# Three-deep score pipeline in the fast attention branch, with the output and turn banks moved and the PE and Vector schedules re-timed

A Trainium2 kernel in raw Bass, reviewed for correctness before it was run.

## The reference

~~~python
import numpy as np
import jax
import jax.numpy as jnp
def _softmax(x, axis=-1):
    return jax.nn.softmax(x, axis=axis)
def _gelu(x):
    return jax.nn.gelu(x, approximate=True)
def _silu(x):
    return jax.nn.silu(x)
def _sigmoid(x):
    return jax.nn.sigmoid(x)
def _layernorm(x, axis=-1, eps=1e-05):
    m = jnp.mean(x, axis=axis, keepdims=True)
    v = jnp.var(x, axis=axis, keepdims=True)
    return (x - m) / jnp.sqrt(v + eps)
def _scatter_add(tgt, idx, src, axis=0):
    return tgt.at[idx].add(src)
def _segment_sum(src, seg, n):
    return jax.ops.segment_sum(src, seg, n)
kernel_name = 'mk_prb_d1_jaxref_r8_c1e1c4'
def setup_inputs(seed: int=0):
    np.random.seed(seed)
    _w = jnp.asarray
    def _L0_attn_setup():
        import jax, jax.numpy as jnp
        import numpy as np
        D_MODEL = 128
        N_HEADS = 16
        HEAD_DIM = D_MODEL // N_HEADS
        D_LATENT = 32
        LAMBDA_DECAY = 0.01
        TIME_STEP = 0.01
        CLAMP = 10000.0
        def _reference_tuple_inner(x, Wq, Wk, Wv, Wo, W_down_kv, W_up_k, W_up_v):
            B, S, _ = x.shape
            q = x @ Wq
            k = x @ Wk
            v = x @ Wv
            latent_kv = (k + v) @ W_down_kv
            k_rec = latent_kv @ W_up_k
            v_rec = latent_kv @ W_up_v
            def heads(t):
                return t.reshape(B, S, N_HEADS, HEAD_DIM).transpose(0, 2, 1, 3)
            qh, kh, vh = (heads(q), heads(k_rec), heads(v_rec))
            scale = 1.0 / (jnp.sqrt(jnp.float32(D_MODEL)) + 1e-08)
            scores = jnp.einsum('bhqd,bhkd->bhqk', qh, kh) * scale
            scores = jnp.clip(jnp.nan_to_num(scores, nan=-1000000000.0), -CLAMP, CLAMP)
            idx = jnp.arange(S, dtype=jnp.float32)
            decay = jnp.exp(-LAMBDA_DECAY * TIME_STEP * jnp.abs(idx[:, None] - idx[None, :]))
            scores = scores * decay[None, None, :, :]
            scores = jnp.clip(jnp.nan_to_num(scores, nan=-1000000000.0), -CLAMP, CLAMP)
            attn = jax.nn.softmax(scores, axis=-1)
            out = jnp.einsum('bhqk,bhkd->bhqd', attn, vh)
            out = out.transpose(0, 2, 1, 3).reshape(B, S, D_MODEL)
            return (out @ Wo, latent_kv)
        key = jax.random.key(seed)
        ks = jax.random.split(key, 8)
        B, S = (2, 256)
        def w(k, i, o):
            return jax.random.normal(k, (i, o), dtype=jnp.float32) * 0.02
        return {'x': jax.random.normal(ks[0], (B, S, D_MODEL), dtype=jnp.float32), 'Wq': w(ks[1], D_MODEL, D_MODEL), 'Wk': w(ks[2], D_MODEL, D_MODEL), 'Wv': w(ks[3], D_MODEL, D_MODEL), 'Wo': w(ks[4], D_MODEL, D_MODEL), 'W_down_kv': w(ks[5], D_MODEL, D_LATENT), 'W_up_k': w(ks[6], D_LATENT, D_MODEL), 'W_up_v': w(ks[7], D_LATENT, D_MODEL)}
    _L0_attn_in = _L0_attn_setup()
    def _L0_ffn_setup():
        import jax, jax.numpy as jnp
        import numpy as np
        E = 8
        TOP_K = 2
        H = 128
        F = 512
        LN_EPS = 1e-12
        key = jax.random.key(seed)
        ks = jax.random.split(key, 9)
        s = lambda k, shape, scale: jax.random.normal(k, shape, dtype=jnp.float32) * scale
        return {'hidden_states': s(ks[0], (4, 256, H), 1.0), 'Wr': s(ks[1], (E, H), 0.02), 'br': jnp.zeros((E,), jnp.float32), 'W1': s(ks[2], (E, F, H), 0.02), 'b1': jnp.zeros((E, F), jnp.float32), 'W2': s(ks[3], (E, H, F), 0.02), 'b2': jnp.zeros((E, H), jnp.float32), 'ln_w': jnp.ones((H,), jnp.float32), 'ln_b': jnp.zeros((H,), jnp.float32)}
    _L0_ffn_in = _L0_ffn_setup()
    _d = {'L0_attn_x': _L0_attn_in['x'], 'L0_attn_Wq': _L0_attn_in['Wq'], 'L0_attn_Wk': _L0_attn_in['Wk'], 'L0_attn_Wv': _L0_attn_in['Wv'], 'L0_attn_Wo': _L0_attn_in['Wo'], 'L0_attn_W_down_kv': _L0_attn_in['W_down_kv'], 'L0_attn_W_up_k': _L0_attn_in['W_up_k'], 'L0_attn_W_up_v': _L0_attn_in['W_up_v'], 'L0_ffn_Wr': _L0_ffn_in['Wr'], 'L0_ffn_br': _L0_ffn_in['br'], 'L0_ffn_W1': _L0_ffn_in['W1'], 'L0_ffn_b1': _L0_ffn_in['b1'], 'L0_ffn_W2': _L0_ffn_in['W2'], 'L0_ffn_b2': _L0_ffn_in['b2'], 'L0_ffn_ln_w': _L0_ffn_in['ln_w'], 'L0_ffn_ln_b': _L0_ffn_in['ln_b']}
    _x0 = _d['L0_attn_x']
    _d['L0_attn_x'] = jax.random.normal(jax.random.fold_in(jax.random.key(seed), 1), (4, 512, 128), dtype=_x0.dtype)
    del _x0
    return _d
def reference(L0_attn_x, L0_attn_Wq, L0_attn_Wk, L0_attn_Wv, L0_attn_Wo, L0_attn_W_down_kv, L0_attn_W_up_k, L0_attn_W_up_v, L0_ffn_Wr, L0_ffn_br, L0_ffn_W1, L0_ffn_b1, L0_ffn_W2, L0_ffn_b2, L0_ffn_ln_w, L0_ffn_ln_b):
    def _L0_attn_ref(x, Wq, Wk, Wv, Wo, W_down_kv, W_up_k, W_up_v):
        import jax, jax.numpy as jnp
        import numpy as np
        D_MODEL = 128
        N_HEADS = 16
        HEAD_DIM = D_MODEL // N_HEADS
        D_LATENT = 32
        LAMBDA_DECAY = 0.01
        TIME_STEP = 0.01
        CLAMP = 10000.0
        def _reference_tuple_inner(x, Wq, Wk, Wv, Wo, W_down_kv, W_up_k, W_up_v):
            B, S, _ = x.shape
            q = x @ Wq
            k = x @ Wk
            v = x @ Wv
            latent_kv = (k + v) @ W_down_kv
            k_rec = latent_kv @ W_up_k
            v_rec = latent_kv @ W_up_v
            def heads(t):
                return t.reshape(B, S, N_HEADS, HEAD_DIM).transpose(0, 2, 1, 3)
            qh, kh, vh = (heads(q), heads(k_rec), heads(v_rec))
            scale = 1.0 / (jnp.sqrt(jnp.float32(D_MODEL)) + 1e-08)
            scores = jnp.einsum('bhqd,bhkd->bhqk', qh, kh) * scale
            scores = jnp.clip(jnp.nan_to_num(scores, nan=-1000000000.0), -CLAMP, CLAMP)
            idx = jnp.arange(S, dtype=jnp.float32)
            decay = jnp.exp(-LAMBDA_DECAY * TIME_STEP * jnp.abs(idx[:, None] - idx[None, :]))
            scores = scores * decay[None, None, :, :]
            scores = jnp.clip(jnp.nan_to_num(scores, nan=-1000000000.0), -CLAMP, CLAMP)
            attn = jax.nn.softmax(scores, axis=-1)
            out = jnp.einsum('bhqk,bhkd->bhqd', attn, vh)
            out = out.transpose(0, 2, 1, 3).reshape(B, S, D_MODEL)
            return (out @ Wo, latent_kv)
        return _reference_tuple_inner(x, Wq, Wk, Wv, Wo, W_down_kv, W_up_k, W_up_v)[0]
    def _L0_ffn_ref(hidden_states, Wr, br, W1, b1, W2, b2, ln_w, ln_b):
        import jax, jax.numpy as jnp
        import numpy as np
        E = 8
        TOP_K = 2
        H = 128
        F = 512
        LN_EPS = 1e-12
        bsz, seqlen, h = hidden_states.shape
        x = hidden_states.reshape(-1, h)
        logits = x @ Wr.T + br
        topk_vals, topk_idx = jax.lax.top_k(logits, TOP_K)
        topk_w = jax.nn.softmax(topk_vals, axis=-1)
        out = jnp.zeros_like(x)
        for e in range(E):
            cw = jnp.sum(topk_w * (topk_idx == e), axis=-1)
            y = jax.nn.gelu(x @ W1[e].T + b1[e], approximate=False) @ W2[e].T + b2[e]
            out = out + cw[:, None] * y
        z = out + x
        mu = jnp.mean(z, axis=-1, keepdims=True)
        var = jnp.mean(jnp.square(z - mu), axis=-1, keepdims=True)
        z = (z - mu) * jax.lax.rsqrt(var + LN_EPS) * ln_w + ln_b
        return z.reshape(bsz, seqlen, h)
    x = L0_attn_x
    xn = _layernorm(x, axis=-1)
    x = x + _L0_attn_ref(xn, L0_attn_Wq, L0_attn_Wk, L0_attn_Wv, L0_attn_Wo, L0_attn_W_down_kv, L0_attn_W_up_k, L0_attn_W_up_v) + _L0_ffn_ref(xn, L0_ffn_Wr, L0_ffn_br, L0_ffn_W1, L0_ffn_b1, L0_ffn_W2, L0_ffn_b2, L0_ffn_ln_w, L0_ffn_ln_b)
    return x
_drawn_inputs = setup_inputs
def setup_inputs(seed=0):
    import zlib
    import numpy as np
    out = dict(_drawn_inputs(seed))
    spreads = {'L0_ffn_br': (0.0, 0.1),
     'L0_ffn_b1': (0.0, 0.8),
     'L0_ffn_b2': (0.0, 0.511),
     'L0_ffn_ln_w': (1.0, 0.2),
     'L0_ffn_ln_b': (0.0, 0.323)}
    factors = {'L0_attn_Wq': 8.0,
     'L0_attn_Wk': 8.0,
     'L0_attn_Wv': 8.0,
     'L0_attn_Wo': 8.0,
     'L0_attn_W_down_kv': 8.0,
     'L0_attn_W_up_k': 8.0,
     'L0_attn_W_up_v': 8.0,
     'L0_ffn_W1': 2.927,
     'L0_ffn_W2': 2.674}
    for name, (base, spread) in spreads.items():
        noise = np.random.default_rng([zlib.crc32(name.encode()), seed]).standard_normal(out[name].shape)
        drawn = base * np.exp(spread * noise) if base else spread * noise
        out[name] = jnp.asarray(drawn.astype(out[name].dtype))
    for name, factor in factors.items():
        out[name] = (out[name] * factor).astype(out[name].dtype)
    return out
~~~

## The kernel before

This version passed the check below.

Parts that the change does not touch are left out, as marked.

~~~python
import concourse.bass as bass
from concourse import mybir
from contextlib import ExitStack
fp32 = mybir.dt.float32
bf16 = mybir.dt.bfloat16
i32 = mybir.dt.int32
ALU = mybir.AluOpType
ACT = mybir.ActivationFunctionType
AX = mybir.AxisListType
P = 128
B, S, D = 4, 512, 128
HEADS, HD = 16, 8
LATENT = 32
EXPERTS, F = 8, 512
QT = S // P
TILES = B * QT
PAIRS = B * HEADS
FC = F // P
CLAMP = 10000.0
SCALE = 1.0 / (float(D) ** 0.5 + 1e-8)
SLOTS = 2
SAFE = 64.0
GROUP = 4
GROUPS = PAIRS // GROUP
UNITS = 2 * PAIRS
QUADS = UNITS // GROUP
PARTS = 3
PRODUCTS = [(0, 0), (0, 1), (1, 0), (0, 2), (2, 0), (1, 1)]
VW = HD + 1
def build(nc, x, wq, wk, wv, wo, w_down, w_up_k, w_up_v, w_router, b_router, w1, b1, w2, b2, ln_w, ln_b,
          decay, identity, fold, mend, head_ones, out):
    with ExitStack() as ctx:
        def sb(name, shape, dt=fp32):
            return ctx.enter_context(nc.sbuf_tensor(name, shape, dt))
        def sem(name):
            return ctx.enter_context(nc.semaphore(name))
        x_sb = sb("x_sb", [P, TILES, D])
        xn = x_sb
        xnT = sb("xnT", [D, TILES * P])
        wq_sb, wk_sb, wv_sb, wo_sb = (sb(n, [D, D]) for n in ("wq_sb", "wk_sb", "wv_sb", "wo_sb"))
        wq_cols = sb("wq_cols", [D, D])
        wdown_sb = sb("wdown_sb", [D, LATENT])
        wup_sb = sb("wup_sb", [LATENT, 2, D])
        wkvT_sb = sb("wkvT_sb", [D, D])
        wlatT_sb = sb("wlatT_sb", [LATENT, D])
        wrec_sb = sb("wrec_sb", [D, 2, D])
        wr_sb = sb("wr_sb", [EXPERTS, D])
        wrT_sb = sb("wrT_sb", [D, EXPERTS])
        rows_sb = sb("rows_sb", [1, EXPERTS + 2 * D])
        rows_bc = sb("rows_bc", [P, EXPERTS + 2 * D])
        ones_row = sb("ones_row", [1, P])
        b1_sb = sb("b1_sb", [EXPERTS * FC, P])
        b1T_sb = sb("b1T_sb", [P, EXPERTS * FC])
        b2_sb = sb("b2_sb", [EXPERTS, D])
        w_raw = sb("w_raw", [P, 2, EXPERTS * FC, P])
        w1_sb, w2_sb = w_raw[:, 0], w_raw[:, 1]
        probs_fast = w_raw[:].rearrange("p a b c -> p (a b c)").rearrange("p (q g n) -> p q g n", q=2, g=GROUP)
        w1T = sb("w1T", [D, EXPERTS * FC, P])
        w2T = sb("w2T", [P, EXPERTS * FC, D])
        ident = sb("ident", [P, P])
        stats = sb("stats", [P, TILES, 6])
        mv = sb("mv", [P, TILES, 2])
# ... lines 63 to 73 left out
        kT_sb = sb("kT_sb", [D, TILES * P])
        v_sb = sb("v_sb", [P, TILES, HEADS, VW])
        attn = qT_sb[:].rearrange("p (t h d) -> p t h d", t=TILES, h=HEADS)
        fold_sb = sb("fold_sb", [P, 2, S])
# ... lines 78 to 90 left out
        parts = sb("parts", [P, 2, PARTS, S], bf16)
        out_heads = sb("out_heads", [P, S])
        inv_fast = sb("inv_fast", [P, QT, GROUP, 1])
        stacked = sb("stacked", [P, 2, 2, HEADS, S], bf16)
        q_rows, k_rows = stacked[:, 0], stacked[:, 1]
        words = stacked[:].rearrange("p a b h s -> p (a b h s)").bitcast(fp32)
        spot = [0]
# ... lines 98 to 115 left out
        ps = ctx.enter_context(nc.psum_tensor("ps", [P, 8, 512], fp32))
        q_scr = nc.dram_tensor("q_scr", (PAIRS, HD, S), fp32, kind="Internal").ap()
        k_scr = nc.dram_tensor("k_scr", (PAIRS, HD, S), fp32, kind="Internal").ap()
# ... lines 119 to 127 left out
        wT_psum, wT_ready = sem("wT_psum"), sem("wT_ready")
        proj_psum, qk_ready, v_ready, logits_ready = (
            sem(n) for n in ("proj_psum", "qk_ready", "v_ready", "logits_ready"))
        gap_ready, gap_exp = sem("gap_ready"), sem("gap_exp")
        scores_ready, scores_read, max_ready, probs_ready = (
# ... lines 133 to 143 left out
        pool_step = sem("pool_step")
        fast_scores, fast_fixed, fast_probs, fast_used, fast_out, fast_heads, fast_outT, fast_done = (
            sem(n) for n in ("fast_scores", "fast_fixed", "fast_probs", "fast_used", "fast_out", "fast_heads",
                             "fast_outT", "fast_done"))
        fast_step, after_step = sem("fast_step"), sem("after_step")
# ... lines 149 to 171 left out
        def _(pool):
# ... lines 173 to 183 left out
            nc.gpsimd.memset(stacked[:], 0.0).then_inc(zeroed, 1)
            nc.gpsimd.memset(v_sb[:, :, :, HD:VW], 1.0).then_inc(v_ones, 1)
            pool.wait_ge(parts_ready, 2 * PARTS)
            split(nc.gpsimd, pool, then, 1, (0, 1))
# ... lines 188 to 193 left out
        def _(sp):
            for b in range(B):
                sp.dma_start(x_sb[:, b * QT:(b + 1) * QT, :],
                             x[b].rearrange("(t p) d -> p t d", p=P)).then_inc(x_in[b], 16)
            for dst, src in ((ident[:], identity), (wk_sb[:], wk), (wv_sb[:], wv), (wq_sb[:], wq),
                             (wdown_sb[:], w_down), (wup_sb[:, 0, :], w_up_k), (wup_sb[:, 1, :], w_up_v),
                             (wr_sb[:], w_router), (wo_sb[:], wo),
# ... lines 201 to 227 left out
            with sp.If(fast == 1):
                for b in range(2, B):
                    sp.wait_ge(fast_scores, (b - 1) * UNITS // B)
                    stack_rows(b)
            with sp.Else():
# ... lines 233 to 255 left out
            sp.wait_ge(stored, TILES * 16)
        @block.tensor
        def _(pe):
            pe.wait_ge(small_in, 15 * 16)
            pe.wait_ge(ones_set, 1)
            nc.tensor.transpose(ps[:, 0, 0:EXPERTS], wr_sb[:], ident[0:EXPERTS, 0:EXPERTS])
            nc.tensor.transpose(ps[:, 0, 8:40], b1_sb[:], ident[0:32, 0:32]).then_inc(prep_psum, 1)
            nc.tensor.matmul(ps[:, 1, 0:EXPERTS + 2 * D], ones_row[:], rows_sb[:], start=True, stop=True).then_inc(prep_psum, 1)
            pe.wait_ge(kv_sum, 1)
            nc.tensor.transpose(ps[:, 2, 0:D], wk_sb[:], ident[:]).then_inc(prep_psum, 1)
            pe.wait_ge(prep_copied, 3)
            nc.tensor.matmul(ps[0:LATENT, 3, 0:D], wdown_sb[:], wkvT_sb[:], start=True, stop=True).then_inc(prep_psum, 1)
            pe.wait_ge(prep_copied, 4)
            nc.tensor.matmul(ps[:, 5, 0:2 * D], wlatT_sb[:], wup_sb[:].rearrange("l a d -> l (a d)"),
                             start=True, stop=True).then_inc(prep_psum, 1)
            pe.wait_ge(prep_copied, 5)
            for b in range(B):
                pe.wait_ge(xn_ready, (b + 1) * QT)
                for t in range(QT):
                    last = nc.tensor.transpose(ps[:, b, t * P:(t + 1) * P], xn[:, b * QT + t, :], ident[:])
                last.then_inc(xnT_psum, 1)
            def norms(b):
# ... lines 278 to 280 left out
                for side in range(2):
                    last = nc.tensor.matmul(ps[0:HEADS, side, :], ones_b[:], squares[:, side, :], start=True, stop=True)
                last.then_inc(norms_psum, 1)
            for b in range(B):
                tok = slice(b * S, (b + 1) * S)
                pe.wait_ge(xnT_ready, b + 1)
                if b:
                    pe.wait_ge(qk_ready, 2 * b)
                    pe.wait_ge(v_ready, b)
                    pe.wait_ge(logits_ready, b)
                nc.tensor.matmul(ps[:, 4, :], wq_cols[:], xnT[:, tok], start=True, stop=True)
                nc.tensor.matmul(ps[:, 5, :], wrec_sb[:, 0, :], xnT[:, tok], start=True, stop=True)
                for t in range(QT):
                    tile = xnT[:, (b * QT + t) * P:(b * QT + t + 1) * P]
                    nc.tensor.matmul(ps[:, 6, t * D:(t + 1) * D], tile, wrec_sb[:, 1, :], start=True, stop=True)
                for t in range(QT):
                    tile = xnT[:, (b * QT + t) * P:(b * QT + t + 1) * P]
                    last = nc.tensor.matmul(ps[:, 7, t * EXPERTS:(t + 1) * EXPERTS], tile, wrT_sb[:], start=True, stop=True)
                last.then_inc(proj_psum, 1)
                if b:
                    norms(b - 1)
            norms(B - 1)
            pe.wait_ge(checks_ready, 1)
            nc.tensor.transpose(ps[0:1, 2, 0:P], all_finite[:], ident[:])
            nc.tensor.transpose(ps[0:1, 2, P:P + HEADS], bound_max[:], ident[0:HEADS, 0:HEADS]).then_inc(checks_psum, 1)
            for g in range(w_groups):
                src, loaded = (w1_sb, w1_in) if g < EXPERTS else (w2_sb, w2_in)
                pe.wait_ge(loaded, 16)
                if g == 0:
                    pe.wait_ge(norms_read, B)
                    pe.wait_ge(flag_ready, 1)
                if g >= 4:
                    pe.wait_ge(wT_ready, g - 3)
                for c in range(FC):
                    last = nc.tensor.transpose(ps[:, g % 4, c * P:(c + 1) * P],
                                               src[:, (g % EXPERTS) * FC + c, :], ident[:])
                last.then_inc(wT_psum, 1)
            pe.wait_ge(wT_ready, w_groups)
            pe.wait_ge(qk_ready, 2 * B)
            pe.wait_ge(v_ready, B)
            fast = pe.value_load(flag[0:1, 0:1], min_val=0, max_val=1)
            with pe.If(fast == 1):
                def scores(n):
                    group, half, g = n // (2 * GROUP), n // GROUP % 2, n % GROUP
                    b, h = divmod(group * GROUP + g, HEADS)
                    if n % (UNITS // B) == 0:
                        pe.wait_ge(rows_in[b % 2], (b // 2 + 1) * len(PRODUCTS) * 2 * 16)
                    if n >= 2:
                        pe.wait_ge(fast_probs, n - 1)
                    for k in range(2):
                        keys = (2 * half + k) * P
                        last = nc.tensor.matmul(ps[:, 2 * (n % 2) + k, :], k_rows[:, b % 2, h, keys:keys + P],
                                                q_rows[:, b % 2, h, :], start=True, stop=True)
                    last.then_inc(fast_scores, 1)
                def outputs(quad, k):
                    group, half = divmod(quad, 2)
                    tile = 2 * half + k
                    if k == 0:
                        pe.wait_ge(fast_probs, (quad + 1) * GROUP)
                    if tile == 0 and group:
                        pe.wait_ge(fast_heads, group)
                    for g in range(GROUP):
                        b, h = divmod(group * GROUP + g, HEADS)
                        last = nc.tensor.matmul(ps[32 * g:32 * g + VW, 4, :], v_sb[:, b * QT + tile, h, :],
                                                probs_fast[:, quad % 2, g, k * S:(k + 1) * S],
                                                start=(tile == 0), stop=(tile == QT - 1))
                    if k == 1:
                        last.then_inc(fast_used, 1)
                def turn(group):
                    pe.wait_ge(fast_heads, group + 1)
                    if group:
                        pe.wait_ge(fast_done, group)
                    for t in range(QT):
                        last = nc.tensor.transpose(ps[:, 5, t * P:(t + 1) * P], out_heads[:, t * P:(t + 1) * P], ident[:])
                    last.then_inc(fast_outT, 1)
                pe.wait_ge(v_ones, 1)
                scores(0)
                scores(1)
                for n in range(2, UNITS + 4):
                    if n < UNITS:
                        scores(n)
                    quad, at = divmod(n - 1 - GROUP, GROUP)
                    if 0 <= quad < QUADS and at < 2:
                        outputs(quad, at)
                    if quad >= 1 and quad % 2 == 0 and at == 2:
                        turn(quad // 2 - 1)
                turn(GROUPS - 1)
                pe.wait_ge(fast_done, GROUPS)
            with pe.Else():
                def scores(pair, u, t):
                    s = t % SLOTS
                    nc.tensor.matmul(ps[:, s, :], q_head[:, u, t * P:(t + 1) * P], k_head[:, u, :],
                                     start=True, stop=True).then_inc(scores_ready, 1)
                def transposes(s):
                    for k in range(QT):
                        last = nc.tensor.transpose(ps[:, 2 + s, k * P:(k + 1) * P], probs[:, s, k * P:(k + 1) * P], ident[:])
                    last.then_inc(probsT_psum, 1)
                def outputs(b, h, s):
                    for k in range(QT):
                        last = nc.tensor.matmul(ps[:, 4 + s, 0:HD], probsT[:, s, k * P:(k + 1) * P],
                                                v_sb[:, bass.ds(b * QT + k, 1), bass.ds(h, 1), 0:HD], start=(k == 0), stop=(k == QT - 1))
                    last.then_inc(attn_psum, 1)
                with pe.Fori(0, B) as b, pe.Fori(0, HEADS // SLOTS) as m:
                    n = b * HEADS + m * SLOTS
                    for u in range(SLOTS):
                        pe.wait_ge(head_in[u], (n * 16 + 32))
                        for t in range(QT):
                            s = t % SLOTS
                            step = (n + u) * QT + t
                            scores(n + u, u, t)
                            pe.wait_ge(probs_ready, step + 1)
                            transposes(s)
                            pe.wait_ge(probsT_ready, step + 1)
                            outputs(b, m * SLOTS + u, s)
                pe.wait_ge(attn_read, PAIRS * QT)
            pe.wait_ge(cw_ready, 1)
            for g in range(4):
                for t in range(4):
                    last = nc.tensor.transpose(ps[0:EXPERTS, g, t * P:(t + 1) * P], cw[:, g * 4 + t, :], ident[:])
            last.then_inc(cwT_psum, 1)
            pe.wait_ge(cwT_ready, 1)
            for g in range(4):
                for t in range(4):
                    last = nc.tensor.matmul(ps[:, g, t * D:(t + 1) * D], cwT[:, g * 4 + t, :], b2_sb[:], start=True, stop=True)
            last.then_inc(bias_psum, 1)
            pe.wait_ge(acc_ready, 1)
            with pe.Fori(0, B) as b:
                for e in range(EXPERTS):
                    for c in range(FC):
                        if e:
                            pe.wait_ge(hidden_ready, b * (EXPERTS * FC) + ((e - 1) * FC + c + 1))
                        nc.tensor.matmul(ps[:, c, :], w1T[:, e * FC + c, :], xnT[:, bass.ds(b * S, S)],
                                         start=True, stop=True).then_inc(hidden_psum, 1)
                    pe.wait_ge(hidden_ready, b * (EXPERTS * FC) + (e + 1) * FC)
                    if e:
                        pe.wait_ge(y_read, b * EXPERTS + e)
                    for c in range(FC):
                        for t in range(QT):
                            last = nc.tensor.matmul(ps[:, 4 + e % 2, t * D:(t + 1) * D],
                                                    hidden[:, e % 2, c, t * P:(t + 1) * P], w2T[:, e * FC + c, :],
                                                    start=(c == 0 and t == 0), stop=(c == FC - 1 and t == QT - 1),
                                                    skip_group_check=True)
                    last.then_inc(y_psum, 1)
            for b in range(B):
                for t in range(QT):
                    last = nc.tensor.transpose(ps[:, b, t * P:(t + 1) * P],
                                               attn[:, b * QT + t, :, :].rearrange("p h d -> p (h d)"), ident[:])
                last.then_inc(attnT_psum, 1)
            pe.wait_ge(y_read, B * EXPERTS)
            for b in range(B):
                pe.wait_ge(attnT_ready, b + 1)
                for t in range(QT):
                    last = nc.tensor.matmul(ps[:, 4 + b, t * D:(t + 1) * D], attnT[:, b * QT + t, :], wo_sb[:],
                                            start=True, stop=True)
                last.then_inc(wo_psum, 1)
        @block.scalar
        def _(act):
            act.wait_ge(var_ready, 1)
            nc.scalar.activation(std[:], newton[:, 0, :], ACT.Sqrt).then_inc(std_ready, 1)
            for b in range(B):
                act.wait_ge(xnT_psum, b + 1)
                nc.scalar.copy(xnT[:, b * S:(b + 1) * S], ps[:, b, :]).then_inc(xnT_ready, 1)
            for b in range(B):
                tok = slice(b * S, (b + 1) * S)
                act.wait_ge(proj_psum, b + 1)
                if b:
                    act.wait_ge(norms_psum, b)
                for side, (kept, scale) in enumerate(((qT_sb, SCALE), (kT_sb, 1.0))):
                    nc.scalar.activation(squares[:, side, :], ps[:, 4 + side, :], ACT.Square, scale=scale,
                                         accum_out=square_sums[:, 2 * b + side:2 * b + side + 1]).then_inc(squares_ready, 1)
                    nc.scalar.mul(kept[:, tok], ps[:, 4 + side, :], scale).then_inc(qk_ready, 1)
            for g in range(0, w_groups):
                dst = w1T if g < EXPERTS else w2T
                act.wait_ge(wT_psum, g + 1)
                nc.scalar.copy(dst[:, (g % EXPERTS) * FC:(g % EXPERTS + 1) * FC, :],
                               ps[:, g % 4, :].rearrange("p (c f) -> p c f", c=FC)).then_inc(wT_ready, 1)
            act.wait_ge(gap_ready, 1)
            nc.scalar.activation(top[:, 5, :], top[:, 4, :], ACT.Exp).then_inc(gap_exp, 1)
            act.wait_ge(flag_ready, 1)
            fast = act.value_load(flag[0:1, 0:1], min_val=0, max_val=1)
            with act.If(fast == 1):
                for n in range(UNITS):
                    quad, g = divmod(n, GROUP)
                    act.wait_ge(fast_fixed, n + 1)
                    if quad >= 2 and g == 0:
                        act.wait_ge(fast_used, quad - 1)
                    nc.scalar.activation(probs_fast[:, quad % 2, g, :].rearrange("p (k q) -> p k q", k=2),
                                         ps[:, 2 * (n % 2):2 * (n % 2) + 2, :], ACT.Exp).then_inc(fast_probs, 1)
            with act.Else():
                with act.Fori(0, PAIRS) as n:
                    for t in range(QT):
                        s = t % SLOTS
                        step = n * QT + t
                        act.wait_ge(max_ready, step + 1)
                        nc.scalar.activation(probs[:, s, :], decayed[:, s, :], ACT.Exp, bias=neg_max[:, s:s + 1],
                                             accum_out=row_sum[:, s:s + 1]).then_inc(probs_ready, 1)
                        act.wait_ge(probsT_psum, step + 1)
                        nc.scalar.copy(probsT[:, s, :], ps[:, 2 + s, :]).then_inc(probsT_ready, 1)
            with act.Fori(0, B) as b:
                for e in range(EXPERTS):
                    if e >= 2:
                        act.wait_ge(y_psum, b * EXPERTS + (e - 1))
                    for c in range(FC):
                        act.wait_ge(hidden_psum, b * (EXPERTS * FC) + (e * FC + c + 1))
                        nc.scalar.activation(hidden[:, e % 2, c, :], ps[:, c, :], ACT.Gelu,
                                             bias=b1T_sb[:, e * FC + c:e * FC + c + 1]).then_inc(hidden_ready, 1)
            for b in range(B):
                act.wait_ge(attnT_psum, b + 1)
                nc.scalar.copy(attnT[:, b * QT:(b + 1) * QT, :], ps[:, b, :].rearrange("p (t f) -> p t f", t=QT)).then_inc(attnT_ready, 1)
            act.wait_ge(z_var, 1)
            nc.scalar.activation(std[:], newton[:, 0, :], ACT.Sqrt).then_inc(z_std, 1)
        @block.vector
        def _(v):
            steps = [0]
            split_done = [0]
            def then(ins, signal=None):
                if signal is None:
                    steps[0] += 1
                    ins.then_inc(dve, 1)
                    v.wait_ge(dve, steps[0])
                else:
                    ins.then_inc(signal, 1)
                    split_done[0] += 1
                    v.wait_ge(signal, split_done[0])
            def refine_rstd(var, eps, waits, signal, done):
                then(nc.vector.tensor_scalar(newton[:, 0, :], var, eps, None, ALU.add))
                nc.vector.tensor_copy(newton[:, 1, :], newton[:, 0, :]).then_inc(signal, 1)
                v.wait_ge(done, 1)
                then(nc.vector.reciprocal(rstd[:], std[:]))
                then(nc.vector.tensor_tensor(newton[:, 2, :], rstd[:], rstd[:], ALU.mult))
                then(nc.vector.tensor_tensor(newton[:, 2, :], newton[:, 2, :], newton[:, 0, :], ALU.mult))
                then(nc.vector.tensor_scalar(newton[:, 2, :], newton[:, 2, :], -0.5, 1.5, ALU.mult, ALU.add))
                then(nc.vector.tensor_tensor(rstd[:], rstd[:], newton[:, 2, :], ALU.mult))
            nc.vector.memset(ones_row[:], 1.0).then_inc(ones_set, 1)
            then(nc.vector.memset(ps[:, 4, :], 0.0))
            for e in range(EXPERTS):
                last = nc.vector.memset(rank[:, :, e:e + 1], float(EXPERTS - e))
            then(last)
            for b in range(B):
                v.wait_ge(x_in[b], 16)
                for t in range(b * QT, (b + 1) * QT):
                    last = nc.vector.bn_stats(stats[:, t, :], x_sb[:, t, :])
            then(last)
            for t in range(TILES):
                last = nc.vector.bn_aggr(mv[:, t, :], stats[:, t, :])
            then(last)
            refine_rstd(mv[:, :, 1], 1e-5, None, var_ready, std_ready)
            for t in range(TILES):
                nc.vector.tensor_scalar(xn[:, t, :], x_sb[:, t, :], mv[:, t, 0:1], rstd[:, t:t + 1],
                                        ALU.subtract, ALU.mult).then_inc(xn_ready, 1)
            v.wait_ge(small_in, 15 * 16)
            nc.vector.tensor_tensor(wk_sb[:], wk_sb[:], wv_sb[:], ALU.add).then_inc(kv_sum, 1)
            then(nc.vector.tensor_copy(wq_cols[:].rearrange("p (d h) -> p d h", h=HEADS),
                                       wq_sb[:].rearrange("p (h d) -> p d h", d=HD)))
            then(nc.vector.tensor_copy(ones_b[:], ones_f[:]))
            v.wait_ge(prep_psum, 1)
            nc.vector.tensor_copy(wrT_sb[:], ps[:, 0, 0:EXPERTS])
            nc.vector.tensor_copy(b1T_sb[:], ps[:, 0, 8:40]).then_inc(prep_copied, 1)
            v.wait_ge(prep_psum, 2)
            nc.vector.tensor_copy(rows_bc[:], ps[:, 1, 0:EXPERTS + 2 * D]).then_inc(prep_copied, 1)
            v.wait_ge(prep_psum, 3)
            nc.vector.tensor_copy(wkvT_sb[:], ps[:, 2, 0:D]).then_inc(prep_copied, 1)
            v.wait_ge(prep_psum, 4)
# ... lines 544 to 547 left out
            nc.vector.tensor_copy(wrec_sb[:, 1, :], ps[:, 5, D:2 * D]).then_inc(prep_copied, 1)
            def norm_maxima(b):
                v.wait_ge(norms_psum, b + 1)
                nc.vector.tensor_reduce(norm_max[:, b, :], ps[0:HEADS, 0:2, :], AX.X, ALU.max).then_inc(norms_read, 1)
            def check_range():
                v.wait_ge(squares_ready, 2 * B)
                then(nc.vector.tensor_scalar(finite[:], square_sums[:], 1e30, None, ALU.is_le))
                v.wait_ge(norms_read, B)
                then(nc.vector.tensor_reduce(all_finite[:], finite[:], AX.X, ALU.min))
                then(nc.vector.tensor_tensor(bound[:], norm_max[:, :, 0], norm_max[:, :, 1], ALU.mult))
                nc.vector.tensor_reduce(bound_max[:], bound[:], AX.X, ALU.max).then_inc(checks_ready, 1)
                v.wait_ge(checks_psum, 1)
                then(nc.vector.tensor_reduce(verdict[:, 0:1], ps[0:1, 2, 0:P], AX.X, ALU.min))
                then(nc.vector.tensor_reduce(verdict[:, 1:2], ps[0:1, 2, P:P + HEADS], AX.X, ALU.max))
                then(nc.vector.tensor_scalar(verdict[:, 2:3], verdict[:, 1:2], SAFE * SAFE, None, ALU.is_le))
                nc.vector.tensor_tensor(flag[:], verdict[:, 2:3], verdict[:, 0:1], ALU.mult).then_inc(flag_ready, 1)
            for b in range(B):
                v.wait_ge(proj_psum, b + 1)
                nc.vector.tensor_copy(v_sb[:, b * QT:(b + 1) * QT, :, 0:HD],
                                      ps[:, 6, :].rearrange("p (k h d) -> p k h d", k=QT, h=HEADS)).then_inc(v_ready, 1)
                nc.vector.tensor_tensor(logits[:, b * QT:(b + 1) * QT, :],
                                        ps[:, 7, 0:QT * EXPERTS].rearrange("p (t e) -> p t e", t=QT),
                                        rows_bc[:, None, 0:EXPERTS].to_broadcast([P, QT, EXPERTS]), ALU.add).then_inc(logits_ready, 1)
                if b:
                    norm_maxima(b - 1)
                if b == 0:
                    split(nc.vector, v, then, 0, (0, 1))
            norm_maxima(B - 1)
            check_range()
            v.wait_ge(logits_ready, B)
            def top_one(values, largest, onehot):
                ranks = top[:, 2, :]
                then(nc.vector.tensor_reduce(largest, values, AX.X, ALU.max))
                then(nc.vector.tensor_tensor(pick[:], values, largest.unsqueeze(2).to_broadcast([P, TILES, EXPERTS]), ALU.is_equal))
                then(nc.vector.tensor_tensor(pick[:], pick[:], rank[:], ALU.mult))
                then(nc.vector.tensor_reduce(ranks, pick[:], AX.X, ALU.max))
                then(nc.vector.tensor_tensor(onehot, rank[:], ranks.unsqueeze(2).to_broadcast([P, TILES, EXPERTS]), ALU.is_equal))
            top_one(logits[:], top[:, 0, :], first[:])
            then(nc.vector.scalar_tensor_tensor(logits[:], first[:], -3.0e38, logits[:], ALU.mult, ALU.add))
            top_one(logits[:], top[:, 1, :], second[:])
            nc.vector.tensor_tensor(top[:, 4, :], top[:, 1, :], top[:, 0, :], ALU.subtract).then_inc(gap_ready, 1)
            v.wait_ge(gap_exp, 1)
            then(nc.vector.tensor_scalar(top[:, 6, :], top[:, 5, :], 1.0, None, ALU.add))
            then(nc.vector.reciprocal(top[:, 6, :], top[:, 6, :]))
            then(nc.vector.tensor_tensor(top[:, 7, :], top[:, 5, :], top[:, 6, :], ALU.mult))
            then(nc.vector.tensor_tensor(first[:], first[:], top[:, 6, :].unsqueeze(2).to_broadcast([P, TILES, EXPERTS]), ALU.mult))
            then(nc.vector.tensor_tensor(second[:], second[:], top[:, 7, :].unsqueeze(2).to_broadcast([P, TILES, EXPERTS]), ALU.mult))
            nc.vector.tensor_tensor(cw[:], first[:], second[:], ALU.add).then_inc(cw_ready, 1)
            v.wait_ge(flag_ready, 1)
            fast = v.value_load(flag[0:1, 0:1], min_val=0, max_val=1)
            with v.If(fast == 1):
                v.wait_ge(const_in, 48)
                def heads(group):
                    v.wait_ge(fast_used, 2 * (group + 1))
                    if group:
                        v.wait_ge(fast_outT, group)
                    nc.vector.tensor_copy(out_heads[:], ps[:, 4, :]).then_inc(fast_heads, 1)
                def normalise(group):
                    b, h = divmod(group * GROUP, HEADS)
                    v.wait_ge(fast_outT, group + 1)
                    if group:
                        v.wait_ge(fast_done, group)
                    turned = ps[:, 5, :].rearrange("p (t g w) -> p t g w", t=QT, g=GROUP)
                    nc.vector.reciprocal(inv_fast[:], turned[:, :, :, HD:VW]).then_inc(fast_step, 1)
                    v.wait_ge(fast_step, group + 1)
                    nc.vector.tensor_tensor(attn[:, b * QT:(b + 1) * QT, h:h + GROUP, :], turned[:, :, :, 0:HD],
                                            inv_fast[:].to_broadcast([P, QT, GROUP, HD]), ALU.mult).then_inc(fast_done, 1)
                for n in range(UNITS + 2 * GROUP):
                    if n < UNITS:
                        half = n // GROUP % 2
                        wide = (2 * half + 2) * P
                        scores = ps[:, 2 * (n % 2):2 * (n % 2) + 2, 0:wide]
                        v.wait_ge(fast_scores, n + 1)
                        nc.vector.tensor_tensor(scores, scores, mend_sb[half][:],
                                                ALU.mult).then_inc(fast_fixed, 1)
                    group, at = divmod(n - 2 * GROUP, 2 * GROUP)
                    if group >= 0 and at == 3:
                        heads(group)
                    if group >= 0 and at == 6:
                        normalise(group)
            with v.Else():
                v.wait_ge(decay_in, 16)
                base = 0
                LOOP = 3
                with v.Fori(0, B) as b, v.Fori(0, HEADS) as h:
                    n = b * HEADS + h
                    for t in range(QT):
                        s = t % SLOTS
                        step = n * QT + t
                        v.wait_ge(scores_ready, step + 1)
                        nc.vector.tensor_scalar(clipped[:, s, :], ps[:, s, :], CLAMP, -CLAMP, ALU.min, ALU.max).then_inc(scores_read, 1)
                        v.wait_ge(scores_read, step + 1)
                        nc.vector.tensor_tensor(decayed[:, s, :], clipped[:, s, :], decay_sb[:, t, :], ALU.mult).then_inc(gen_step, 1)
                        v.wait_ge(gen_step, step * LOOP + (base + 1))
                        nc.vector.tensor_reduce(row_max[:, s:s + 1], decayed[:, s, :], AX.X, ALU.max).then_inc(gen_step, 1)
                        v.wait_ge(gen_step, step * LOOP + (base + 2))
                        nc.vector.tensor_scalar(neg_max[:, s:s + 1], row_max[:, s:s + 1], -1.0, None, ALU.mult).then_inc(max_ready, 1)
                        v.wait_ge(probs_ready, step + 1)
                        nc.vector.reciprocal(inv_sum[:, s:s + 1], row_sum[:, s:s + 1]).then_inc(gen_step, 1)
                        v.wait_ge(gen_step, step * LOOP + (base + 3))
                        v.wait_ge(attn_psum, step + 1)
                        nc.vector.tensor_scalar(attn[:, bass.ds(b * QT + t, 1), bass.ds(h, 1), :], ps[:, 4 + s, 0:HD].unsqueeze(1).unsqueeze(1), inv_sum[:, s:s + 1], None,
                                                ALU.mult).then_inc(attn_read, 1)
            v.wait_ge(cwT_psum, 1)
            then(nc.vector.tensor_copy(cwT.rearrange("e t p -> e (t p)"), ps[0:EXPERTS, 0:4, :].rearrange("e g p -> e (g p)")))
            nc.vector.tensor_copy(top[:, 3, :], top[:, 2, :]).then_inc(cwT_ready, 1)
            v.wait_ge(bias_psum, 1)
            nc.vector.tensor_tensor(acc[:], ps[:, 0:4, :].rearrange("p g (t d) -> p (g t) d", t=4), xn[:], ALU.add).then_inc(acc_ready, 1)
            v.wait_ge(acc_ready, 1)
            with v.Fori(0, B) as b:
                for e in range(EXPERTS):
# ... lines 659 to 661 left out
                    for t in range(QT):
                        tile = acc[:, bass.ds(b * QT + t, 1), :]
                        last = nc.vector.scalar_tensor_tensor(
                            tile, ps[:, 4 + e % 2, t * D:(t + 1) * D], cw[:, bass.ds(b * QT + t, 1), e], tile,
                            ALU.mult, ALU.add)
                    last.then_inc(y_read, 1)
# ... lines 668 to 678 left out
            then(last)
            wide = lambda a: rows_bc[:, None, EXPERTS + a * D:EXPERTS + (a + 1) * D].to_broadcast([P, TILES, D])
            then(nc.vector.tensor_tensor(z, z, wide(0), ALU.mult))
            then(nc.vector.tensor_tensor(z, z, wide(1), ALU.add))
            v.wait_ge(x_back, B * 16)
            then(nc.vector.tensor_tensor(z, z, x_again, ALU.add))
# ... lines 685 to 688 left out
NAMES = ["L0_attn_x", "L0_attn_Wq", "L0_attn_Wk", "L0_attn_Wv", "L0_attn_Wo", "L0_attn_W_down_kv",
         "L0_attn_W_up_k", "L0_attn_W_up_v", "L0_ffn_Wr", "L0_ffn_br", "L0_ffn_W1", "L0_ffn_b1",
         "L0_ffn_W2", "L0_ffn_b2", "L0_ffn_ln_w", "L0_ffn_ln_b"]
def kernel(**inputs):
# ... lines 693 to 696 left out
    arrays = {name: np.ascontiguousarray(inputs[name]) for name in NAMES}
    at = np.arange(S, dtype=np.float32)
    arrays["decay"] = np.exp(np.float32(-0.01 * 0.01) * np.abs(at[:, None] - at[None, :])).astype(np.float32)
    rate = 0.01 * 0.01
    place = np.arange(S, dtype=np.float64)
# ... lines 702 to 704 left out
    arrays["head_ones"] = np.tile(np.eye(HEADS, dtype=np.float32), (HD, 1))
    arrays["identity"] = np.eye(P, dtype=np.float32)
    arrays = {n: arrays[n] for n in NAMES + ["decay", "identity", "fold", "mend", "head_ones"]}
    aps = [nc.dram_tensor(n, a.shape, mybir.dt.from_np(a.dtype), kind="ExternalInput").ap() for n, a in arrays.items()]
    out = nc.dram_tensor("out", (B, S, D), fp32, kind="ExternalOutput").ap()
# ... lines 710 to 713 left out
~~~

## The change

The fast attention path kept two score units in flight, in PSUM banks 0–3, with head outputs in bank 4 and their transposes in bank 5. This version gives scores a third bank pair, moving the outputs to bank 6 and the transposes to bank 7, so that PE, Vector and Scalar can each work on a different unit. The zeroing of the output bank moves to after the projections, which use bank 6 for V. The output, head-copy, transpose and normalise steps are placed later in the unrolled loops so that each engine seldom waits.

~~~diff
--- before.py
+++ after.py
@@ -23,8 +23,10 @@
 GROUP = 4
 GROUPS = PAIRS // GROUP
 UNITS = 2 * PAIRS
 QUADS = UNITS // GROUP
+SCORE_SLOTS = 3
+OUT_BANK, TURN_BANK = 6, 7
 PARTS = 3
 PRODUCTS = [(0, 0), (0, 1), (1, 0), (0, 2), (2, 0), (1, 1)]
 VW = HD + 1
 def build(nc, x, wq, wk, wv, wo, w_down, w_up_k, w_up_v, w_router, b_router, w1, b1, w2, b2, ln_w, ln_b,
@@ -324,13 +326,13 @@
                     group, half, g = n // (2 * GROUP), n // GROUP % 2, n % GROUP
                     b, h = divmod(group * GROUP + g, HEADS)
                     if n % (UNITS // B) == 0:
                         pe.wait_ge(rows_in[b % 2], (b // 2 + 1) * len(PRODUCTS) * 2 * 16)
-                    if n >= 2:
-                        pe.wait_ge(fast_probs, n - 1)
+                    if n >= SCORE_SLOTS:
+                        pe.wait_ge(fast_probs, n - SCORE_SLOTS + 1)
                     for k in range(2):
                         keys = (2 * half + k) * P
-                        last = nc.tensor.matmul(ps[:, 2 * (n % 2) + k, :], k_rows[:, b % 2, h, keys:keys + P],
+                        last = nc.tensor.matmul(ps[:, 2 * (n % SCORE_SLOTS) + k, :], k_rows[:, b % 2, h, keys:keys + P],
                                                 q_rows[:, b % 2, h, :], start=True, stop=True)
                     last.then_inc(fast_scores, 1)
                 def outputs(quad, k):
                     group, half = divmod(quad, 2)
@@ -340,9 +342,9 @@
                     if tile == 0 and group:
                         pe.wait_ge(fast_heads, group)
                     for g in range(GROUP):
                         b, h = divmod(group * GROUP + g, HEADS)
-                        last = nc.tensor.matmul(ps[32 * g:32 * g + VW, 4, :], v_sb[:, b * QT + tile, h, :],
+                        last = nc.tensor.matmul(ps[32 * g:32 * g + VW, OUT_BANK, :], v_sb[:, b * QT + tile, h, :],
                                                 probs_fast[:, quad % 2, g, k * S:(k + 1) * S],
                                                 start=(tile == 0), stop=(tile == QT - 1))
                     if k == 1:
                         last.then_inc(fast_used, 1)
@@ -350,22 +352,20 @@
                     pe.wait_ge(fast_heads, group + 1)
                     if group:
                         pe.wait_ge(fast_done, group)
                     for t in range(QT):
-                        last = nc.tensor.transpose(ps[:, 5, t * P:(t + 1) * P], out_heads[:, t * P:(t + 1) * P], ident[:])
+                        last = nc.tensor.transpose(ps[:, TURN_BANK, t * P:(t + 1) * P], out_heads[:, t * P:(t + 1) * P], ident[:])
                     last.then_inc(fast_outT, 1)
                 pe.wait_ge(v_ones, 1)
-                scores(0)
-                scores(1)
-                for n in range(2, UNITS + 4):
+                for n in range(UNITS + 3 * GROUP):
                     if n < UNITS:
                         scores(n)
-                    quad, at = divmod(n - 1 - GROUP, GROUP)
+                    quad, at = divmod(n - GROUP - 2, GROUP)
                     if 0 <= quad < QUADS and at < 2:
                         outputs(quad, at)
-                    if quad >= 1 and quad % 2 == 0 and at == 2:
-                        turn(quad // 2 - 1)
-                turn(GROUPS - 1)
+                    group, at = divmod(n - 4 * GROUP, 2 * GROUP)
+                    if group >= 0 and at == 0:
+                        turn(group)
                 pe.wait_ge(fast_done, GROUPS)
             with pe.Else():
                 def scores(pair, u, t):
                     s = t % SLOTS
@@ -464,9 +464,9 @@
                     act.wait_ge(fast_fixed, n + 1)
                     if quad >= 2 and g == 0:
                         act.wait_ge(fast_used, quad - 1)
                     nc.scalar.activation(probs_fast[:, quad % 2, g, :].rearrange("p (k q) -> p k q", k=2),
-                                         ps[:, 2 * (n % 2):2 * (n % 2) + 2, :], ACT.Exp).then_inc(fast_probs, 1)
+                                         ps[:, 2 * (n % SCORE_SLOTS):2 * (n % SCORE_SLOTS) + 2, :], ACT.Exp).then_inc(fast_probs, 1)
             with act.Else():
                 with act.Fori(0, PAIRS) as n:
                     for t in range(QT):
                         s = t % SLOTS
@@ -511,9 +511,8 @@
                 then(nc.vector.tensor_tensor(newton[:, 2, :], newton[:, 2, :], newton[:, 0, :], ALU.mult))
                 then(nc.vector.tensor_scalar(newton[:, 2, :], newton[:, 2, :], -0.5, 1.5, ALU.mult, ALU.add))
                 then(nc.vector.tensor_tensor(rstd[:], rstd[:], newton[:, 2, :], ALU.mult))
             nc.vector.memset(ones_row[:], 1.0).then_inc(ones_set, 1)
-            then(nc.vector.memset(ps[:, 4, :], 0.0))
             for e in range(EXPERTS):
                 last = nc.vector.memset(rank[:, :, e:e + 1], float(EXPERTS - e))
             then(last)
             for b in range(B):
@@ -572,8 +571,10 @@
                     norm_maxima(b - 1)
                 if b == 0:
                     split(nc.vector, v, then, 0, (0, 1))
             norm_maxima(B - 1)
+            v.wait_ge(v_ready, B)
+            then(nc.vector.memset(ps[:, OUT_BANK, :], 0.0))
             check_range()
             v.wait_ge(logits_ready, B)
             def top_one(values, largest, onehot):
                 ranks = top[:, 2, :]
@@ -600,31 +601,32 @@
                 def heads(group):
                     v.wait_ge(fast_used, 2 * (group + 1))
                     if group:
                         v.wait_ge(fast_outT, group)
-                    nc.vector.tensor_copy(out_heads[:], ps[:, 4, :]).then_inc(fast_heads, 1)
+                    nc.vector.tensor_copy(out_heads[:], ps[:, OUT_BANK, :]).then_inc(fast_heads, 1)
                 def normalise(group):
                     b, h = divmod(group * GROUP, HEADS)
                     v.wait_ge(fast_outT, group + 1)
                     if group:
                         v.wait_ge(fast_done, group)
-                    turned = ps[:, 5, :].rearrange("p (t g w) -> p t g w", t=QT, g=GROUP)
+                    turned = ps[:, TURN_BANK, :].rearrange("p (t g w) -> p t g w", t=QT, g=GROUP)
                     nc.vector.reciprocal(inv_fast[:], turned[:, :, :, HD:VW]).then_inc(fast_step, 1)
                     v.wait_ge(fast_step, group + 1)
                     nc.vector.tensor_tensor(attn[:, b * QT:(b + 1) * QT, h:h + GROUP, :], turned[:, :, :, 0:HD],
                                             inv_fast[:].to_broadcast([P, QT, GROUP, HD]), ALU.mult).then_inc(fast_done, 1)
-                for n in range(UNITS + 2 * GROUP):
+                for n in range(UNITS + 3 * GROUP):
                     if n < UNITS:
                         half = n // GROUP % 2
                         wide = (2 * half + 2) * P
-                        scores = ps[:, 2 * (n % 2):2 * (n % 2) + 2, 0:wide]
+                        scores = ps[:, 2 * (n % SCORE_SLOTS):2 * (n % SCORE_SLOTS) + 2, 0:wide]
                         v.wait_ge(fast_scores, n + 1)
                         nc.vector.tensor_tensor(scores, scores, mend_sb[half][:],
                                                 ALU.mult).then_inc(fast_fixed, 1)
-                    group, at = divmod(n - 2 * GROUP, 2 * GROUP)
-                    if group >= 0 and at == 3:
+                    group, at = divmod(n - 3 * GROUP, 2 * GROUP)
+                    if 0 <= group < GROUPS and at == 0:
                         heads(group)
-                    if group >= 0 and at == 6:
+                    group, at = divmod(n - 4 * GROUP, 2 * GROUP)
+                    if group >= 0 and at == 2:
                         normalise(group)
             with v.Else():
                 v.wait_ge(decay_in, 16)
                 base = 0
~~~

## The check

The check is the build for the chip, then a run in the instruction-level simulator with its race detector on. The run must end, and the outputs must be finite and agree with the reference within bounds. The ways it can end:

A. it passes
B. a data race: two accesses to the same memory (SBUF, PSUM or DRAM) that nothing orders, a PSUM bank conflict among them
C. a semaphore race: a wait that different increments can meet, or an increment or clear that is not ordered with a wait and can change what the wait sees
D. deadlock or hang: instructions wait on each other for ever, whether the build finds the cycle, the simulator stops, or the run times out
E. NaN or inf turns up in an output or on the way
F. wrong values: finite, but they differ from the reference by more than the check allows
G. a read of memory that was never written or still holds another tile's data, or an access out of bounds
H. the build refuses the kernel: no space, an operand or instruction that the hardware rules do not allow, or a check of the builder such as low-precision accumulation
I. the chip stops the program with an error

## The review, before the run

Constants: UNITS = 128, QUADS = 32, GROUPS = 16. Both the PE and the Vector loop run n = 0..139.

**Score slots (banks 0–5).**
- PE writes slot n%3 after `fast_probs >= n - SCORE_SLOTS + 1` = n−2. That count means units 0..n−3 are exponentiated, and n−3 is the slot's last user.
- Vector scales in place after `fast_scores >= n+1`, and Scalar reads after `fast_fixed >= n+1`. All three engines index with n % SCORE_SLOTS.
- Units 0–2 need no slot wait. Banks 0–3 are free through `wT_ready` and `flag_ready`. Banks 4–5 were last read by Scalar, covered by `pe.wait_ge(qk_ready, 2 * B)`.

**OUT_BANK (6).**
- V projections used it. Vector has waited on `proj_psum` 4, and the new `v.wait_ge(v_ready, B)` closes its own reads before the memset.
- At that point PE can touch only banks 0–3 and Scalar only 4–5.
- The first `outputs` waits for `fast_probs >= 4`. That descends from Vector multiplies issued after the memset's `then` wait.
- Each later group waits for `fast_heads >= group` at tile 0. `heads` waits for `fast_used >= 2*(group+1)`.
- Rows 9–31 of each quadrant hold zeros, so the transpose reads nothing unwritten. Each quadrant has its own start flag at tile 0.
- The old bank-4 memset can go: the q projection overwrites that whole bank.

**TURN_BANK (7).**
- The last earlier reader is the logits add, closed by `v.wait_ge(logits_ready, B)` before any `heads`; `turn` waits on `heads`.
- `turn(g)` also waits for `fast_done >= g`, so the previous normalise has finished reading.
- `out_heads` is protected by `fast_outT` in `heads`. `inv_fast` is protected by `fast_done` and `fast_step`.

**Schedule and deadlock (least trusted).** Positions for group g:
- PE issues `outputs(2g+1, 1)` at n = 8g+11.
- Vector runs `heads(g)` at 8g+12, which needs scores up to 8g+12 and `turn(g−1)` from PE n = 8g+8. Both are issued in time.
- PE reaches `outputs(2g+2, 0)` at 8g+14 and needs `heads(g)`. Vector needs only scores 8g+12 for that, already issued.
- PE runs `turn(g)` at 8g+16. It needs `heads(g)` and `normalise(g−1)`, the latter at Vector n = 8g+10.
- Vector runs `normalise(g)` at 8g+18, after scores that PE issues after the turn. `heads(g+1)` follows at 8g+20.
- Scalar starts quad q at unit 4q and needs `outputs(q−2, 1)` from PE n = 4q−1. PE there needs Scalar only through unit 4q−5 for outputs and 4q−4 for scores. No cycle exists.

**Tail.** The last outputs fall at n = 130 and 131, `heads(15)` at 132, `turn(15)` at 136, `normalise(15)` at 138. All are below 140. Totals are `fast_used` 32 and `fast_heads`, `fast_outT` and `fast_done` 16 each, so `pe.wait_ge(fast_done, GROUPS)` is met. No group 16 is reached.

**probs_fast.** `outputs(quad, 0)` waits for 4(quad+1) exponentials. Scalar overwrites a half only after `fast_used >= quad - 1`, so quad−2 is consumed.

**Row reload.** The SP waits on `fast_scores` 32 and 64 still mean the batch using that buffer is finished. PE's `rows_in` waits are unchanged.

**After the branch.** The final waits cover every score read and both moved banks. The later `ps[:, 4 + b, ...]` writes to banks 4–7 are ordered. The fallback branch never touches bank 6.

**`dve` counts.** One `then` moves, and its counter is assigned in program order, so Vector's own waits stay right. Only a literal `dve` wait in lines not shown could break; none is visible.

**Shapes and numerics.** The highest score slice is 4:6, output partitions start at 0/32/64/96 as before, and the arithmetic is the same. Old and new filler rows are both ignored by `normalise`.

Chances: A 0.92, B 0.025, C 0.01, D 0.02, E 0.005, F 0.01, G 0.005, H 0.004, I 0.001.

Forecast: A.

## The result

The version passed the check.

## An earlier try

An earlier version of this change failed with a data race:

~~~text
PsumBankConflict: PSUM bank conflict (core 0): DVE READ(ps) and the earlier PE WRITE(ps) both use PSUM bank 7, partitions 0-31, and nothing orders them: the earlier instruction is PE instruction #716 and engine DVE is only synchronized with PE instructions through #712. Two engines may not access one 2048-byte PSUM bank within the same 32-partition quadrant at the same time, reads included and whether or not their bytes overlap (here partitions 0-127 on PE and 0-127 on DVE): the bank is one single-ported RAM per partition and the hardware does not arbitrate. On trn2 the NEFF runs to completion and NRT reports TRAINIUM_NC_ERROR_TYPE_PSUM_COLLISION (NRT_EXEC_COMPLETED_WITH_ERR, code 1004), a colliding read can return corrupted data and a colliding Activation or DVE write is mostly dropped; measured for every pairing of a PE write, an Activation read or write and a DVE read or write in one block, clean across quadrants and across banks. Order the two with a semaphore wait, or put them on different banks. (neuron-cc's scheduler fences such pairs, in a pass concourse does not run; Tile serializes the accesses to each PSUM bank.)
[cut]
~~~

From that version to this one:

~~~diff
--- before.py
+++ after.py
@@ -359,19 +359,18 @@
                 for n in range(UNITS + 3 * GROUP):
                     if n < UNITS:
                         scores(n)
                     quad, at = divmod(n - GROUP - 2, GROUP)
                     if 0 <= quad < QUADS and at < 2:
                         outputs(quad, at)
                     group, at = divmod(n - 4 * GROUP, 2 * GROUP)
                     if group >= 0 and at == 0:
                         turn(group)
-                turn(GROUPS - 1)
                 pe.wait_ge(fast_done, GROUPS)
             with pe.Else():
                 def scores(pair, u, t):
                     s = t % SLOTS
                     nc.tensor.matmul(ps[:, s, :], q_head[:, u, t * P:(t + 1) * P], k_head[:, u, :],
                                      start=True, stop=True).then_inc(scores_ready, 1)
                 def transposes(s):
                     for k in range(QT):
                         last = nc.tensor.transpose(ps[:, 2 + s, k * P:(k + 1) * P], probs[:, s, k * P:(k + 1) * P], ident[:])
@@ -622,19 +621,18 @@
                         v.wait_ge(fast_scores, n + 1)
                         nc.vector.tensor_tensor(scores, scores, mend_sb[half][:],
                                                 ALU.mult).then_inc(fast_fixed, 1)
                     group, at = divmod(n - 3 * GROUP, 2 * GROUP)
                     if 0 <= group < GROUPS and at == 0:
                         heads(group)
                     group, at = divmod(n - 4 * GROUP, 2 * GROUP)
                     if group >= 0 and at == 2:
                         normalise(group)
-                normalise(GROUPS - 1)
             with v.Else():
                 v.wait_ge(decay_in, 16)
                 base = 0
                 LOOP = 3
                 with v.Fori(0, B) as b, v.Fori(0, HEADS) as h:
                     n = b * HEADS + h
                     for t in range(QT):
                         s = t % SLOTS
                         step = n * QT + t
~~~

## Which parts matter

Each of these was run through the same check:

- the change without its part at lines 468 to 515 (from `ps[:, 2 * (n % 2):2 * (n % 2) + 2, :], ACT.Exp).then_inc(fast_probs, 1`) of the kernel before: failed with a data race ("PsumBankConflict: PSUM bank conflict (core 0): Activation READ(ps) and the earlier PE WRITE(ps) both use PSUM bank 0, partitions 0-31, and nothing orders them: the earlier instruction is PE instruction #143 and engine Activation is only synchronized with PE instructions through #142. Two engines may not access one 2048-byte PSUM bank within the same 32-partition quadrant at the same time, reads included and whether or not their bytes overlap (here partitions 0-127 on PE and 0-127 on Activation): the bank is one single-ported RAM per partition and the har")
- the change without its part at lines 576 to 604 (from `check_range()`) of the kernel before: failed with a data race ("PsumBankConflict: PSUM bank conflict (core 0): DVE READ(ps) and the earlier Activation READ(ps) both use PSUM bank 4, partitions 0-31, and nothing orders them: the earlier instruction is Activation instruction #50 and engine DVE is only synchronized with Activation instructions through #48. Two engines may not access one 2048-byte PSUM bank within the same 32-partition quadrant at the same time, reads included and whether or not their bytes overlap (here partitions 0-127 on Activation and 0-127 on DVE): the bank is one single-ported RAM per partition and")

## Why

The riskiest places are the score slots shared by three engines, the two moved banks, and the tail of the re-timed loops. The failing runs decide one point about each.

The instruction numbers below are counted from the printed code, with PE and Scalar instructions starting at 1 and waits left out. `w_groups` is taken as 16, two times `EXPERTS`; its definition is not printed, but the counts agree with all three messages.

**Score slots.** PE writes unit n into slot n%3 after `pe.wait_ge(fast_probs, n - SCORE_SLOTS + 1)`. That wait means units 0 to n−3 have been read. It protects the slot only if every engine indexes with `SCORE_SLOTS`.

The run without lines 468 to 515 kept `n % 2` on Scalar. PE issues 136 instructions before the branch, so unit 2 is #141 and #142, and #143 is unit 3's first matmul, into bank 0. Scalar's unit 2 would then read banks 0 and 1, having waited only for unit 2. That is the reported conflict: write #143, synchronized through #142. The same part also restored the early bank-4 memset, which the message does not involve.

**Output bank.** The copy in `heads` must follow the outputs to `OUT_BANK`, because banks 4 and 5 are now score slot 2. In the run without lines 576 to 604, Vector read bank 4. Scalar has 38 instructions before its exponentials, so unit 9 is #48 and unit 11 is #50.

Vector at n = 12 has waited for the scores of unit 12, which waited for `fast_probs >= 10`, hence #48. Unit 11 sits in slot 2, banks 4 and 5, and nothing orders Vector against it. In the passing version `heads` reads bank 6, after `v.wait_ge(fast_used, 2 * (group + 1))`. PE reopens that bank only after `pe.wait_ge(fast_heads, group)`.

**Turn bank and the tail.** `turn(g)` falls at PE n = 8g+16 and `normalise(g)` at Vector n = 8g+18. For group 15 these are 136 and 138, both inside `range(UNITS + 3 * GROUP)`, whose last n is 139.

The earlier try also had `turn(GROUPS - 1)` and `normalise(GROUPS - 1)` after the loops. Scores are 256 PE instructions, outputs 256 and turns 64, so the last transpose of `turn(15)` is #712. The duplicate is #713 to #716.

Its waits, `fast_heads >= 16` and `fast_done >= 15`, hold before `normalise(15)` has finished. The only PE signal that `normalise(15)` waits for is `fast_outT >= 16`, which covers #712. So bank 7 was rewritten while Vector could be reading it. Removing the two calls gave the version that passed.

A different slip would hang. `turn` and `normalise` are guarded only by `group >= 0`. A PE range reaching n = 144 would call `turn(16)`, which waits for a seventeenth `fast_heads` that never comes (not run).

**The memset.** It now follows `v.wait_ge(v_ready, B)` on the V copies out of bank 6. PE's first outputs follow it through `fast_probs`, which descends from later Vector multiplies. Its zeros are probably not what keeps the numbers right: in the kernel before, the q projection overwrote bank 4 after its memset, and that version passed.

**Not settled.** No run isolates the memset or its `v_ready` wait, because the second part also held the `heads` copy. No run restores only one of the two duplicate calls. No run varies the PE and Vector positions, so freedom from deadlock rests on the pass and on counting. Which Vector read met #716 is also open.

## On a chip

The Trainium skill's page "PSUM — Partial Sum Buffer" says the chip does not arbitrate bank collisions, so the orderings above must hold on the chip as well; the simulator's race check is the only test of them shown. Whether the third score slot saves time on a chip rests on nothing shown.

## The review in hindsight

The forecast was right. The step that decided it is the tail count: "`turn(15)` at 136, `normalise(15)` at 138. All are below 140." That places the last group inside both loops exactly once, and the earlier try failed because group 15 ran again after them. The slot check, "All three engines index with n % SCORE_SLOTS", is the property that the first left-out run broke.

Two remarks on the review do not bear on the outcome. The review says "Rows 9–31 of each quadrant hold zeros, so the transpose reads nothing unwritten". That is true, but the zeros are not needed for it, since the V projections had already written all of bank 6.

It also gave the least trust to "Schedule and deadlock", while every failure shown is a bank conflict, though its chances did put B above D. Its check of the three-slot indexing was one line, without the numbers for a mismatched engine.

## What to carry to other kernels

When a ring of PSUM slots gets deeper, check that the producer's wait and every engine's index use the same depth, since here one engine left on the old modulus collided at unit 2. When a bank changes its purpose, follow each of its readers to the new bank. When an unrolled loop is lengthened, count the last group's trip and remove any drain call after the loop that now repeats it: a wait already met by the first call does not order the second after work begun since.
